# A change to a kernel

A Trainium2 kernel in raw Bass. Each change is traced through the code before it is run; then its result is given, and at the end why.

## The inputs

From the reference program:

~~~python
kernel_name = 'mk_macaron_d1_jaxref_r8_f244ec'
_drawn_inputs = setup_inputs
def setup_inputs(seed: int=0):
    np.random.seed(seed)
    _w = jnp.asarray
    def _L0_attn_setup():
        import jax, jax.numpy as jnp
        import numpy as np
        B, T, D, P, ALPHA, PR = (4, 512, 128, 64, 4, 64)
        key = jax.random.key(seed)
        ks = jax.random.split(key, 9)
        g = lambda k, shape, scale: jax.random.normal(k, shape, jnp.float32) * scale
        return {'x': jax.random.normal(ks[0], (B, T, D), jnp.float32), 'W_toP': g(ks[1], (D, P), D ** (-0.5)), 'W_U': g(ks[2], (D, P, ALPHA), D ** (-0.5)), 'W_F': g(ks[3], (D, P), D ** (-0.5)), 'W_V': g(ks[4], (P, ALPHA), 1.0), 'W_lam': g(ks[5], (P, PR), P ** (-0.5)), 'B_mat': g(ks[6], (P, PR), P ** (-0.5)), 'C_mat': g(ks[7], (PR, P), PR ** (-0.5)), 'W_fromP': g(ks[8], (P, D), P ** (-0.5))}
    _L0_attn_in = _L0_attn_setup()
    def _L0_ffn_setup():
        import jax, jax.numpy as jnp
        import numpy as np
        HIDDEN = 128
        NUM_EXPERTS = 8
        TOP_K = 2
        B, S = (2, 256)
        key = jax.random.key(seed)
        k1, k2, k3, k4, k5 = jax.random.split(key, 5)
        d, dff, E = (HIDDEN, 4 * HIDDEN, NUM_EXPERTS)
        x = jax.random.normal(k1, (B, S, d), dtype=jnp.float32)
        W1 = jax.random.normal(k2, (E, d, dff), dtype=jnp.float32) * (1.0 / np.sqrt(d))
        b1 = jax.random.normal(k3, (E, dff), dtype=jnp.float32) * 0.01
        W2 = jax.random.normal(k4, (E, dff, d), dtype=jnp.float32) * (1.0 / np.sqrt(dff))
        b2 = jax.random.normal(k5, (E, d), dtype=jnp.float32) * 0.01
        return {'x': x, 'W1': W1, 'b1': b1, 'W2': W2, 'b2': b2}
    _L0_ffn_in = _L0_ffn_setup()
    _d = {'L0_attn_x': _L0_attn_in['x'], 'L0_attn_W_toP': _L0_attn_in['W_toP'], 'L0_attn_W_U': _L0_attn_in['W_U'], 'L0_attn_W_F': _L0_attn_in['W_F'], 'L0_attn_W_V': _L0_attn_in['W_V'], 'L0_attn_W_lam': _L0_attn_in['W_lam'], 'L0_attn_B_mat': _L0_attn_in['B_mat'], 'L0_attn_C_mat': _L0_attn_in['C_mat'], 'L0_attn_W_fromP': _L0_attn_in['W_fromP'], 'L0_ffn_W1': _L0_ffn_in['W1'], 'L0_ffn_b1': _L0_ffn_in['b1'], 'L0_ffn_W2': _L0_ffn_in['W2'], 'L0_ffn_b2': _L0_ffn_in['b2']}
    _x0 = _d['L0_attn_x']
    _d['L0_attn_x'] = jax.random.normal(jax.random.fold_in(jax.random.key(seed), 1), (16, 512, 128), dtype=_x0.dtype)
    del _x0
    return _d
def setup_inputs(seed=0):
    import zlib
    import numpy as np
    out = dict(_drawn_inputs(seed))
    spreads = {}
    factors = {'L0_ffn_b1': 8.0, 'L0_ffn_b2': 8.0}
    for name, (base, spread) in spreads.items():
        noise = np.random.default_rng([zlib.crc32(name.encode()), seed]).standard_normal(out[name].shape)
        drawn = base * np.exp(spread * noise) if base else spread * noise
        out[name] = jnp.asarray(drawn.astype(out[name].dtype))
    for name, factor in factors.items():
        out[name] = (out[name] * factor).astype(out[name].dtype)
    return out
~~~

## The kernel

This version passes the check below. Parts that the changes do not touch are left out, as marked.

~~~python
from contextlib import ExitStack
import concourse.bass as bass
from concourse import mybir
F32, F16, I32 = mybir.dt.float32, mybir.dt.float16, mybir.dt.int32
ALU = mybir.AluOpType
ACT = mybir.ActivationFunctionType
AX = mybir.AxisListType
PE_E, ACT_E, DVE_E = mybir.EngineType.PE, mybir.EngineType.Activation, mybir.EngineType.DVE
P = 128
EPS = 1e-5
def macaron_kernel(nc, x, W_toP, W_U, W_F, W_V, W_lam, B_mat, C_mat, W_fromP, W1, b1, W2, b2, out):
    B, T, D = x.shape
    E, _, DFF = W1.shape
    R = W_lam.shape[1]
    NA = W_U.shape[2]
    N = B * T
    NT = N // P
    FT = 256
    SUB = FT // P
    NJ = N // FT + E - 1
    NB = NJ * SUB
    CH = DFF // P
    RW = D + 2
    SLOTS = 4
    LOOPED = (NJ - SLOTS - 3) // SLOTS * SLOTS
    AHEAD, BEHIND = 3, 2
# ... lines 27 to 32 stand in the diff
    x_t = x.rearrange("b (t p) d -> p (b t) d", p=P)
    with ExitStack() as ctx:
        def sb(name, shape, dt=F32):
            return ctx.enter_context(nc.sbuf_tensor(name, shape, dt))
        def sem(name):
            return ctx.enter_context(nc.semaphore(name))
        rows = nc.dram_tensor("rows", [N + 1, RW], F32, kind="Internal").ap()
        x1d = nc.dram_tensor("x1d", [N, D], F32, kind="Internal").ap()
        rows_t = rows[1:N + 1, :].rearrange("(t p) d -> p t d", p=P)
        x1_t = x1d.rearrange("(t p) d -> p t d", p=P)
        ps = ctx.enter_context(nc.psum_tensor("ps", [P, 8, 512], F32))
        H = [ps[:, 2 * e:2 * e + 2, :].rearrange("p a (b n) -> p (a b) n", n=FT) for e in range(2)]
        Y = [ps[:, 4 + k, :].rearrange("p (s n) -> p s n", s=SUB) for k in range(2)]
        XTP = ps[:, 6, 0:FT]
        X = sb("X", [P, NT, RW])
        bn = sb("bn", [P, NT, 6])
        w1s = sb("w1s", [P, E, WS], F16)
        w2s = sb("w2s", [P, E, CH, 2 * P], F16)
        w1r = sb("w1r", [P, E, DFF])
        w2r = sb("w2r", [P, E, CH, D])
        b1r = sb("b1r", [E * CH, P])
        b1t = sb("b1t", [P, E * CH])
        b2r = sb("b2r", [P, E, D])
        b2t = sb("b2t", [P, E, D])
        onehot_b = sb("onehot_b", [P, NT // GRP, P, GRP], F16)
        onehot_a = sb("onehot_a", [P, NT // GRP, NB, GRP], F16)
        iota_rep = sb("iota_rep", [P, P, GRP], F16)
        sq = sb("sq", [P, 4])
        zeros = sb("zeros", [P, RW])
        sq_junk = sb("sq_junk", [P, E * CH])
        sums = sb("sums", [P, 3])
        scl_i = sb("scl_i", [P, 3], I32)
        scl = scl_i[:].bitcast(F32)
        sbit = sb("sbit", [P, 3], I32)
        ident = sb("ident", [P, P])
        ones = sb("ones", [P, P])
        ones16 = sb("ones16", [P, P], F16)
        upper16 = sb("upper16", [P, P], F16)
        ones_row = sb("ones_row", [P, E * NT], F16)
        iota_i = sb("iota_i", [P, P], I32)
        iota_f = sb("iota_f", [P, P])
        tokid_i = sb("tokid_i", [P, NT // GRP, GRP], I32)
        tokid = sb("tokid", [P, NT], F16)
        goff = sb("goff", [P, NT // GRP])
        jstart_i = sb("jstart_i", [P, NJ + 1], I32)
        jstart = sb("jstart", [P, NJ + 1])
        cls_s = sb("cls_s", [P, NT])
        r_i = sb("r_i", [P, NT], I32)
        r_f = sb("r_f", [P, NT])
# ... lines 82 to 88 stand in the diff
        n8_i = sb("n8_i", [P, E], I32)
        pc = sb("pc", [P, E + 1])
        sh8 = sb("sh8", [P, E])
        pos = sb("pos", [P, NT])
        b_h = sb("b_h", [P, NT], F16)
# ... lines 94 to 96 left out
        gm = sb("gm", [P, NT // GRP, NB])
        g_f = sb("g_f", [P, NB])
        s_f = sb("s_f", [P, NB])
# ... lines 100 to 106 left out
        tab_b1 = sb("tab_b1", [P, NJ + 1, 2], I32)
        tab_b2 = sb("tab_b2", [P, NJ + 1], I32)
        l_a = sb("l_a", [P, NT])
        l_b = sb("l_b", [P, NT])
        l_c = sb("l_c", [P, NT])
# ... lines 112 to 117 stand in the diff
        xlo = [sb(f"xlo{k}", [P, FT], F16) for k in range(2)]
        h32 = [sb(f"h32_{e}", [P, CH, FT]) for e in range(2)]
        hhi = [[sb(f"hhi{k}{e}", [P, CH, FT], F16) for e in range(2)] for k in range(2)]
        hlo = [[sb(f"hlo{k}{e}", [P, CH, FT], F16) for e in range(2)] for k in range(2)]
        O = [sb(f"O{k}", [P, SUB, D]) for k in range(SLOTS)]
# ... lines 123 to 131 left out
        wfp = sb("wfp", [R, D])
        wA = sb("wA", [P, 2 * R])
        wB = sb("wB", [P, 2 * R])
        wL = sb("wL", [P, P])
        m1 = sb("m1", [P, D])
        m2 = [sb(f"m2{h}", [P, D]) for h in range(2)]
# ... lines 138 to 144 stand in the diff
        x1_in = [sem(f"x1_in{c}") for c in range(NX)]
        w_in = [sem(f"w_in{i}") for i in range(4)]
        a_in = sem("a_in")
        zero_row = sem("zero_row")
        rows_out = [sem("rows_out0"), sem("rows_out1")]
# ... lines 150 to 153 left out
        sq_done = sem("sq_done")
        sum_pe = sem("sum_pe")
        sum_in = sem("sum_in")
        scale_ready = sem("scale_ready")
        b1_scaled = sem("b1_scaled")
        b1_t = sem("b1_t")
        w1_hi = sem("w1_hi")
        w1_full = sem("w1_full")
        w2_hi = sem("w2_hi")
        w1_split = sem("w1_split")
        w2_split = sem("w2_split")
        b2_ready = sem("b2_ready")
        att_pool = sem("att_pool")
        att_t = sem("att_t")
        att_ts = sem("att_ts")
        att_m = sem("att_m")
# ... lines 170 to 184 stand in the diff
        pool_past = sem("pool_past")
        gath = [sem(f"gath{k}") for k in range(SLOTS)]
        xn_ready = sem("xn_ready")
        xt_ready = sem("xt_ready")
        xhi_ready = sem("xhi_ready")
# ... lines 190 to 200 left out
        mxn = sem("mxn")
        mxt = sem("mxt")
        mev = sem("mev")
        mu = sem("mu")
# ... lines 205 to 209 left out
        mout = sem("mout")
# ... lines 211 to 228 left out
        def steps(eng, r, step, load, last):
# ... lines 230 to 244 left out
            for j in range(SLOTS + LOOPED, last + 1):
# ... lines 246 to 248 left out
        def table(engine, tab, width, top, back=0):
            held = {}
            def load(off, t, n):
# ... lines 252 to 254 left out
                _, vals = nc.values_load_multi_w_load_instructions(
                    tab[0:1, bass.ds(t * (SLOTS * width) + tiles[0] * width, len(tiles) * width)], engines=[engine],
                    min_val=0, max_val=top,
                    skip_runtime_bounds_check_because="the table is worked out from classes clamped to 0 .. E - 1")
                for i, m in enumerate(tiles):
                    held[m] = vals[i * width:(i + 1) * width]
# ... lines 261 to 266 stand in the diff
            link(v.tensor_scalar(tmp, in0, scalar, None, op0))
            return v.tensor_tensor(out, tmp, in1, op1)
        def moments(v, link, t0, n):
            s = slice(t0, t0 + n)
            a, b, c, w, y, yi = (z[:, s] for z in (l_a, l_b, l_c, l_v, l_y, l_i))
            me, qe, mo, qo = (bn[:, s, i] for i in (1, 2, 4, 5))
            v.tensor_tensor(a, me, mo, ALU.add)
            v.tensor_tensor(b, me, mo, ALU.subtract)
            link(v.tensor_tensor(c, qe, qo, ALU.add))
            v.tensor_scalar(X[:, s, D], a, 0.5, None, ALU.mult)
            link(fused(v, link, w, y, b, 0.25, b, ALU.mult, ALU.mult))
            link(fused(v, link, b, c, c, 1.0 / D, w, ALU.mult, ALU.add))
            link(v.tensor_scalar(w, b, EPS, None, ALU.add))
            link(v.tensor_scalar(yi, w.bitcast(I32), -0.5, float(0x5F3759DF), ALU.mult, ALU.add))
            g = yi.bitcast(F32)
            for _ in range(3):
                link(v.tensor_tensor(a, g, g, ALU.mult))
                link(fused(v, link, c, a, a, -0.5, w, ALU.mult, ALU.mult))
                link(fused(v, link, y, c, c, 1.5, g, ALU.add, ALU.mult))
                g = y
            return v.tensor_copy(X[:, s, D + 1], y)
        def class_sum(v, link, t0, n):
            s = slice(t0, t0 + n)
            link(v.tensor_tensor(l_a[:, s], X[:, s, 0], X[:, s, 1], ALU.add))
            link(fused(v, link, l_b[:, s], l_c[:, s], X[:, s, D], -2.0, l_a[:, s], ALU.mult, ALU.add))
            return v.tensor_tensor(cls_s[:, s], l_b[:, s], l_y[:, s], ALU.mult)
        def chain(eng, step_done):
            count = [0]
            def link(ins):
                count[0] += 1
                ins.then_inc(step_done, 1)
                eng.wait_ge(step_done, count[0])
            return link
        @block.sync
# ... lines 301 to 306 stand in the diff
                "p (e d) -> p e d", e=E)).then_inc(w_in[3], 16)
            sp.wait_ge(const_dve, 1)
            sp.dma_start(rows[0:1, :], zeros[0:1, 0:RW]).then_inc(zero_row, 16)
            sp.wait_ge(stats_ready, 1)
            for g in range(2):
                s = slice(g * NT // 2, (g + 1) * NT // 2)
                sp.dma_start(rows_t[:, s, :], X[:, s, :]).then_inc(rows_out[0], 16)
            sp.wait_ge(rows_out[0], 32)
            for k in range(SLOTS):
                sp.wait_ge(scat[k], 16 * SUB * of_slot(k))
            for c in range(NX):
                sp.dma_start(X[:, c * XC:(c + 1) * XC, 0:D], x1_t[:, c * XC:(c + 1) * XC, :]).then_inc(x1_in[c], 16)
            for g in range(NPAIR // 2):
                sp.wait_ge(ln3_ready[g], 1)
                s = slice(2 * g * XC, 2 * (g + 1) * XC)
                sp.dma_start(rows_t[:, s, :], X[:, s, :]).then_inc(rows_out[1], 16)
            sp.wait_ge(rows_out[1], 16 * NPAIR // 2)
            for k in range(SLOTS):
                sp.wait_ge(scat[k], 2 * 16 * SUB * of_slot(k))
        @block.gpsimd
        def _(pool):
            nc.gpsimd.iota(iota_i[:], [[1, P]], base=0, channel_multiplier=0)
            nc.gpsimd.iota(tokid_i[:], [[0, NT // GRP], [P, GRP]], base=1, channel_multiplier=1)
            nc.gpsimd.iota(jstart_i[:], [[FT, NJ + 1]], base=0, channel_multiplier=0).then_inc(const_pool, 1)
# ... lines 331 to 333 left out
            nc.gpsimd.affine_select(out=upper16[:], in_=upper16[:], compare_op=ALU.is_gt, fill=0.0, base=0,
# ... lines 335 to 338 left out
            link(g.tensor_tensor(wu[:], wu[:], wv[:], ALU.mult))
            for a in range(NA):
                ins = g.tensor_tensor(wt[:], wu[:, :, a], (wt if a else wtop)[:], ALU.add)
                if a < NA - 1:
                    link(ins)
            ins.then_inc(att_pool, 1)
            g.tensor_copy(wA[:, R:2 * R], wf[:])
            g.tensor_copy(wB[:, 0:R], wf[:]).then_inc(att_pool, 1)
            def exponent(col, bound):
                link(g.tensor_scalar(sbit[:, col], bound.bitcast(I32), 2.0 ** -23, 60.0, ALU.mult, ALU.max))
                link(g.tensor_scalar(sbit[:, col], sbit[:, col], -0.5, (156.0 + 254.0) / 2 - 0.25, ALU.mult, ALU.add))
            def power(col):
                return g.tensor_scalar(scl_i[:, col], sbit[:, col], 2.0 ** 23, None, ALU.mult)
            c1, c2, c3 = slice(0, 1), slice(1, 2), slice(2, 3)
            pool.wait_ge(sum_in, 1)
            link(g.tensor_scalar(sums[:, c2], sums[:, c2], 4.0, None, ALU.mult))
            link(g.tensor_scalar(sums[:, c1], sums[:, c1], 4.0 * D, None, ALU.mult))
# ... lines 356 to 391 stand in the diff
                        nc.gpsimd.indirect_dma_start(
                            out=G[tile.slot][:, s, :], out_offset=None, in_=rows,
                            in_offset=bass.IndirectOffsetOnAxis(ap=idx[:, s:s + 1], axis=0)).then_inc(gath[tile.slot], 16)
                def scatter(tile, idx):
# ... lines 396 to 400 left out
                def step(tile, loop=False):
                    if tile.off == -1:
                        pool.wait_ge(route_ready, 1 + r)
                        pool.wait_ge(rows_out[r], 32 if r == 0 else 16 * (NPAIR // 2))
# ... lines 405 to 425 left out
        def _(act):
            nc.scalar.dma_start(b1r[:], b1.rearrange("e (c p) -> (e c) p", p=P)).then_inc(w_in[1], 16)
            nc.scalar.dma_start(wtop[:], W_toP).then_inc(a_in, 16)
            nc.scalar.dma_start(wu[:], W_U).then_inc(a_in, 16)
            nc.scalar.dma_start(wv[:], W_V.rearrange("p a -> (p a)")[None, :].to_broadcast([P, R * NA]).rearrange(
# ... lines 431 to 438 left out
            nc.scalar.activation(sq[:, 3:4], zeros[:, 0:1], ACT.Sigmoid)
            act.wait_ge(const_dve, 4)
            nc.scalar.activation(iota_rep[:], iota_f[:].rearrange("p (n a) -> p n a", a=1).to_broadcast([P, P, GRP]),
                                 ACT.Copy).then_inc(iota_ready, 1)
            act.wait_ge(att_t, 1)
            nc.scalar.activation(wtT[:], ps[0:R, 5, 0:P], ACT.Copy)
            nc.scalar.activation(cT2[:, 0:R], ps[0:R, 4, 0:R], ACT.Copy)
            nc.scalar.activation(cT2[:, R:2 * R], ps[0:R, 4, 0:R], ACT.Copy).then_inc(att_ts, 1)
            act.wait_ge(att_m, 1)
            act.wait_ge(att_pool, 2)
            nc.scalar.activation(wA[:, 0:R], ps[:, 3, 0:R], ACT.Copy)
            nc.scalar.activation(wB[:, R:2 * R], ps[:, 3, 0:R], ACT.Copy)
            nc.scalar.activation(m1[:], ps[:, 2, 0:D], ACT.Copy)
            nc.scalar.activation(m2[0][0:R, :], ps[0:R, 5, FT:FT + D], ACT.Copy)
            nc.scalar.activation(m2[1][R:2 * R, :], ps[R:2 * R, 5, FT:FT + D], ACT.Copy).then_inc(att_w, 1)
# ... lines 454 to 475 stand in the diff
                def relu(tile, e):
                    act.wait_ge(h_ready[e], tile.done())
                    if tile.off >= 1:
                        act.wait_ge(lo_done[e], (tile + -1).done())
                    bias = b1t[:, bass.ds(held[tile.off][e], CH)]
                    for c in range(CH):
                        ins = nc.scalar.activation(h32[e][:, c, :], H[e][:, c, :], ACT.Relu,
                                                   bias=bias[:, c:c + 1])
                    ins.then_inc(relu_done[e], 1)
                def step(tile, loop=False):
                    if has(tile, loop, 0):
                        relu(tile, 0)
                    if has(tile, loop, 1):
# ... lines 489 to 492 left out
                        nc.scalar.activation(xhi[nxt.k][:], XTP, ACT.Copy).then_inc(xhi_ready, 1)
                    if has(tile, loop, 0):
# ... lines 495 to 497 left out
                            act.wait_ge(y_ready, (tile + -2).done())
                        nc.scalar.activation(hhi[tile.k][1][:], h32[1][:], ACT.Copy).then_inc(hi_act, 1)
                act.wait_ge(route_ready, 1 + r)
                steps(act, r, step, load, NJ - 1)
# ... lines 502 to 511 stand in the diff
                    act.wait_ge(mlam, q)
                nc.scalar.activation(FG[R:2 * R, :], ps[R:2 * R, 2, :], ACT.Sigmoid)
                nc.scalar.activation(FG[0:R, :], ps[0:R, 3, :], ACT.Sigmoid).then_inc(mfg, 1)
                if q >= 2:
                    act.wait_ge(mscan, q - 1)
                nc.scalar.activation(UU[q % 2][0:R, :], ps[0:R, 2, :], ACT.Copy)
                nc.scalar.activation(UU[q % 2][R:2 * R, :], ps[R:2 * R, 3, :], ACT.Copy).then_inc(muu, 1)
                if q + 1 < NPAIR:
# ... lines 520 to 525 stand in the diff
            pe.wait_ge(const_pool, 2)
            pe.wait_ge(const_dve, 3)
            pe.wait_ge(w_in[1], 16)
            nc.tensor.transpose(ps[:, 6, FT:FT + E * CH], b1r[:], ident[0:E * CH, 0:E * CH]).then_inc(b1_t, 1)
            pe.wait_ge(att_pool, 1)
            nc.tensor.transpose(ps[0:R, 5, 0:P], wt[:], ident[:])
            nc.tensor.transpose(ps[0:R, 4, 0:R], cm[:], ident[0:R, 0:R]).then_inc(att_t, 1)
            pe.wait_ge(att_ts, 1)
# ... lines 534 to 554 stand in the diff
            def ffn(r):
                held, load = table(PE_E, tab_w[:].rearrange("p j e -> p (j e)"), 2, (E - 1) * WS, back=1)
                w1v = w1s[:].rearrange("p e f -> p (e f)")
                w2v = w2s[:].rearrange("p e c f -> p (e c f)")
                def layer1(tile, e):
# ... lines 560 to 562 left out
                    for c in range(CH):
                        hi = w1v[:, bass.ds(held[tile.off][e] + c * P, P)]
                        lo = w1v[:, bass.ds(held[tile.off][e] + DFF + c * P, P)]
# ... lines 566 to 568 left out
                        ins = nc.tensor.matmul(o, lo, xhi[tile.k][:], start=False, stop=True)
                    ins.then_inc(h_ready[e], 1)
                def layer2(tile, e):
# ... lines 572 to 574 left out
                    for c in range(CH):
                        w = w2v[:, bass.ds(held[tile.off][e] + c * 2 * P, 2 * P)]
                        wh = w2v[:, bass.ds(held[tile.off][e] + c * 2 * P, P)]
                        for s in range(SUB):
                            tok = slice(s * P, (s + 1) * P)
# ... lines 580 to 582 left out
                            ins = nc.tensor.matmul(Y[tile.k][:, s, 0:P], hlo[tile.k][e][:, c, tok], wh, start=False,
                                                   stop=(e == 1 and c == CH - 1), skip_group_check=True)
                    if e == 1:
                        ins.then_inc(y_ready, 1)
                def step(tile, loop=False):
# ... lines 588 to 590 left out
                    if nxt:
# ... lines 592 to 594 left out
                        for s in range(SUB):
                            ins = nc.tensor.transpose(XTP[:, s * P:(s + 1) * P], xn[:, s, :], ident[:])
                        ins.then_inc(xt_ready, 1)
# ... lines 598 to 606 left out
            pe.wait_ge(w1_split, 1)
            pe.wait_ge(w2_split, 1)
            ffn(0)
            def xpose(q):
                pe.wait_ge(mxn, q + 1)
                if q >= 1:
                    pe.wait_ge(mev, q)
                for u in range(XC):
                    ins = nc.tensor.transpose(ps[:, u // 4, (u % 4) * P:(u % 4 + 1) * P], XN[q % 2][:, u, :], ident[:])
                ins.then_inc(mxt, 1)
            def outp(q):
                pe.wait_ge(mscan, q + 1)
                if q >= 1:
                    pe.wait_ge(mx2, q)
# ... lines 621 to 627 stand in the diff
            xpose(0)
            for q in range(NPAIR):
                pe.wait_ge(mev, q + 1)
# ... lines 631 to 638 stand in the diff
                if q >= 1:
                    pe.wait_ge(msig, q)
                nc.tensor.matmul(ps[:, 4, :], wL[:], FG[:], start=True, stop=True).then_inc(mlam, 1)
                if q >= 1:
                    outp(q - 1)
            outp(NPAIR - 1)
# ... lines 645 to 647 left out
        def _(dve):
            v = nc.vector
            link = chain(dve, dve_step)
            def row_stats(c):
                for t in range(c * XC, (c + 1) * XC):
                    ins = v.bn_stats(bn[:, t, :], X[:, t, 0:D])
                return ins
            v.memset(zeros[:], 0.0)
            v.memset(wL[:], 0.0).then_inc(const_dve, 1)
            v.memset(ident[:], 1.0)
            v.memset(upper16[:], 1.0).then_inc(const_dve, 1)
            v.memset(ones[:], 1.0)
            v.memset(ones16[:], 1.0)
            v.memset(ones_row[:], 1.0)
# ... lines 662 to 667 stand in the diff
                v.memset(goff[:, g:g + 1], float(g * GRP * P))
            v.memset(goff[:, 0:1], 0.0).then_inc(const_dve, 1)
            dve.wait_ge(const_pool, 1)
            v.tensor_copy(iota_f[:], iota_i[:]).then_inc(const_dve, 1)
            v.tensor_copy(jstart[:], jstart_i[:])
            link(v.tensor_copy(tokid[:], tokid_i[:].rearrange("p g t -> p (g t)")))
            for c in range(NX):
                dve.wait_ge(x_in[c], 16)
                ins = row_stats(c)
            link(ins)
            moments(v, link, 0, NT).then_inc(stats_ready, 1)
            dve.wait_ge(stats_ready, 1)
            link(class_sum(v, link, 0, NT))
            def sort(r):
                link(v.tensor_copy(r_i[:], cls_s[:]))
                link(v.tensor_copy(r_f[:], r_i[:]))
                v.tensor_tensor(r_a[:], r_f[:], cls_s[:], ALU.is_gt)
                link(v.tensor_tensor(r_b[:], r_f[:], cls_s[:], ALU.is_lt))
                v.scalar_tensor_tensor(out=l_a[:], in0=cls_s[:], scalar=0.0, in1=r_a[:], op0=ALU.is_ge, op1=ALU.mult)
                link(v.scalar_tensor_tensor(out=l_b[:], in0=cls_s[:], scalar=0.0, in1=r_b[:], op0=ALU.is_lt,
                                            op1=ALU.mult))
                link(v.tensor_tensor(r_a[:], r_f[:], l_a[:], ALU.subtract))
                link(v.tensor_tensor(r_i[:], r_a[:], l_b[:], ALU.add))
                link(v.tensor_scalar(r_i[:], r_i[:], E - 1, None, ALU.bitwise_and))
                link(v.tensor_copy(r_f[:], r_i[:]))
                v.tensor_tensor(oh[:], r_f[:, None, :].to_broadcast([P, E, NT]),
# ... lines 694 to 703 stand in the diff
                link(v.tensor_scalar(n8_i[:], n8_i[:], 8, 8, ALU.arith_shift_right, ALU.arith_shift_left))
# ... lines 705 to 711 stand in the diff
                link(v.tensor_reduce(pos[:], posv[:].rearrange("p e t -> p t e"), AX.X, ALU.add))
                link(v.tensor_copy(r_i[:], pos[:]))
                v.tensor_scalar(a_i[:], r_i[:], 7, None, ALU.arith_shift_right)
                link(v.tensor_scalar(b_i[:], r_i[:], P - 1, None, ALU.bitwise_and))
                v.tensor_copy(a_h[:], a_i[:])
                link(v.tensor_copy(b_h[:], b_i[:]))
                if r == 0:
                    dve.wait_ge(iota_ready, 1)
                for g in range(NT // GRP):
# ... lines 721 to 730 stand in the diff
                                    ALU.is_equal).then_inc(sel_b, 1)
                link(v.tensor_tensor(tcmp[:], jstart[:].rearrange("p (j a) -> p j a", a=1).to_broadcast([P, NJ + 1, E]),
                                     pc[:, None, 1:E + 1].to_broadcast([P, NJ + 1, E]), ALU.is_ge))
                link(v.tensor_reduce(tcls[:], tcmp[:], AX.X, ALU.add))
                link(v.tensor_scalar(tcls[:], tcls[:], float(E - 1), None, ALU.min))
                link(v.tensor_scalar(tcl1[:], tcls[:], float(E - 1), -float(E), ALU.is_ge, ALU.mult))
                link(v.scalar_tensor_tensor(out=tcl1[:], in0=tcls[:], scalar=1.0, in1=tcl1[:], op0=ALU.add, op1=ALU.add))
                for col, (src, by) in enumerate(((tcls, WS), (tcl1, WS), (tcls, CH), (tcl1, CH), (tcls, D))):
                    ins = v.tensor_scalar(tabf[:, col, :], src[:], float(by), None, ALU.mult)
                link(ins)
                v.tensor_copy(tab_w[:], tabf[:, 0:2, :].rearrange("p c j -> p j c"))
                v.tensor_copy(tab_b1[:], tabf[:, 2:4, :].rearrange("p c j -> p j c"))
# ... lines 743 to 751 stand in the diff
                link(v.tensor_scalar(s_f[:], g_f[:], 0.0, float(2 * N + 1), ALU.is_equal, ALU.mult))
                v.scalar_tensor_tensor(out=places[:, AHEAD + BEHIND:, SUB:2 * SUB], in0=g_f[:].rearrange("p (j s) -> p j s", s=SUB),
                                       scalar=-1.0, in1=s_f[:].rearrange("p (j s) -> p j s", s=SUB), op0=ALU.add,
                                       op1=ALU.add).then_inc(route_ready, 1)
            sort(0)
            dve.wait_ge(w2_hi, 1)
            v.scalar_tensor_tensor(out=w2s[:, :, :, P:2 * P], in0=w2r[:], scalar=scl[:, 1:2], in1=w2s[:, :, :, 0:P],
                                   op0=ALU.mult, op1=ALU.subtract).then_inc(w2_split, 1)
            dve.wait_ge(b2_ready, 1)
            dve.wait_ge(scale_ready, 3)
            def ffn(r):
                held, load = table(DVE_E, tab_b2[:], 1, (E - 1) * D)
                b2v = b2t[:].rearrange("p e d -> p (e d)")
                def normalise(tile):
# ... lines 766 to 768 left out
                    for s in range(SUB):
                        g = G[tile.slot]
                        ins = v.tensor_scalar(xn[:, s, :], g[:, s, 0:D], g[:, s, D:D + 1], g[:, s, D + 1:D + 2],
                                              ALU.subtract, ALU.mult)
                    ins.then_inc(xn_ready, 1)
                def step(tile, loop=False):
# ... lines 775 to 782 left out
                    if has(tile, loop, 1):
                        dve.wait_ge(xhi_ready, nxt.done())
                        v.tensor_tensor(xlo[nxt.k][:], XTP, xhi[nxt.k][:], ALU.subtract).then_inc(xlo_ready, 1)
                    if has(tile, loop, 0):
                        dve.wait_ge(hi_dve, tile.done())
                        v.tensor_tensor(hlo[tile.k][0][:], h32[0][:], hhi[tile.k][0][:],
                                        ALU.subtract).then_inc(lo_done[0], 1)
                        if tile.off >= SLOTS:
                            dve.wait_ge(scat[tile.slot], (tile + -SLOTS).moved())
                        for s in range(SUB):
                            ins = v.tensor_tensor(O[tile.slot][:, s, :], G[tile.slot][:, s, 0:D],
                                                  b2v[:, bass.ds(held[tile.off][0], D)], ALU.add)
                        ins.then_inc(res_done, 1)
                    if has(tile, loop, 2):
                        normalise(tile + 2)
                    if tile.off >= 1:
# ... lines 799 to 801 left out
                        v.scalar_tensor_tensor(out=o, in0=Y[prev.k][:, :, 0:P], scalar=scl[:, 2:3], in1=o, op0=ALU.mult,
                                               op1=ALU.add).then_inc(y_half, 1)
                        dve.wait_ge(y_half, prev.done())
                        v.scalar_tensor_tensor(out=o, in0=Y[prev.k][:, :, P:2 * P], scalar=scl[:, 2:3], in1=o,
                                               op0=ALU.mult, op1=ALU.add).then_inc(o_ready, 1)
                    if has(tile, loop, 0):
                        dve.wait_ge(hi_act, tile.done())
                        v.tensor_tensor(hlo[tile.k][1][:], h32[1][:], hhi[tile.k][1][:],
# ... lines 810 to 829 stand in the diff
                    s = slice(q * XC + 4 * h, q * XC + 4 * h + 4)
                    ins = v.tensor_tensor(X[:, s, 0:D], X[:, s, 0:D],
                                          ps[:, 5 + h, :].rearrange("p (t d) -> p t d", d=D), ALU.add)
                ins.then_inc(mx2, 1)
                dve.wait_ge(mx2, q + 1)
                ins = row_stats(q)
# ... lines 836 to 846 stand in the diff
                if q >= 2:
# ... lines 848 to 859 stand in the diff
            class_sum(v, link, 2 * last * XC, 2 * XC).then_inc(ln3_ready[last], 1)
            for g in range(last + 1):
                dve.wait_ge(ln3_ready[g], 1)
            sort(1)
            ffn(1)
# ... lines 865 to 882 left out
~~~

## The check

Each version is built for the chip and then run in the instruction-level simulator with its race detector on. The run must end, and the outputs must be finite and agree with the reference within bounds. A version can fail by a data race, a semaphore race, a deadlock, NaN or inf, wrong values, a read of memory that it has not written, or a refusal by the build. The simulator fills memory that was never written with NaN and refuses most reads of bytes that still belong to an earlier tile.

## Change 1, to the kernel above

~~~diff
--- before.py
+++ after.py
@@ -27,6 +27,8 @@
     XC = 8
     NX = NT // XC
     NPAIR = B // 2
+    GROUPS2 = ((0, 1), (1, 1)) + tuple((q, 2) for q in range(2, NPAIR, 2))
+    group2 = [g for g, (_, n) in enumerate(GROUPS2) for _ in range(n)]
     GRP = 16
     WS = CH * 2 * P
     assert D == P and T == 4 * P and N // 2 >= 2048 and NJ % 2 == 1 and XC * P == 2 * T
@@ -82,7 +84,7 @@
         r_a = sb("r_a", [P, NT])
         r_b = sb("r_b", [P, NT])
         oh = sb("oh", [P, E, NT], F16)
-        cum = sb("cum", [P, E * NT])
+        cum = sb("cum", [P, 1 + E * NT])
         posv = sb("posv", [P, E, NT])
         t8 = sb("t8", [P, E + 1])
         n8 = sb("n8", [P, E])
@@ -112,6 +114,7 @@
         l_v = sb("l_v", [P, NT])
         l_i = sb("l_i", [P, NT], I32)
         l_y = sb("l_y", [P, NT])
+        nmr = sb("nmr", [P, NT])
         G = [sb(f"G{k}", [P, SUB, RW]) for k in range(SLOTS)]
         xn = sb("xn", [P, SUB, D])
         xhi = [sb(f"xhi{k}", [P, FT], F16) for k in range(2)]
@@ -138,7 +141,10 @@
         pool1 = w1r[:].rearrange("p e f -> p (e f)")
         pool2 = w2r[:].rearrange("p e c d -> p (e c d)")
         XN = [pool2[:, k * XC * D:(k + 1) * XC * D].rearrange("p (t d) -> p t d", d=D) for k in range(2)]
-        XT = [pool2[:, (2 + k) * XC * D:(3 + k) * XC * D].rearrange("p (h t) -> p h t", h=2) for k in range(2)]
+        NXT = 3
+        pool3 = onehot_b[:].rearrange("p g n t -> p (g n t)").bitcast(F32)
+        XT = [z.rearrange("p (h t) -> p h t", h=2) for z in (
+            pool2[:, 2 * XC * D:3 * XC * D], pool2[:, 3 * XC * D:4 * XC * D], pool3[:, 0:XC * D])]
         FG = pool1[:, 0:T]
         UU, LAM, SS = ([pool1[:, (1 + 2 * i + k) * T:(2 + 2 * i + k) * T] for k in range(2)] for i in range(3))
         x_in = [sem(f"x_in{c}") for c in range(NX)]
@@ -170,15 +176,14 @@
         att_w = sem("att_w")
         iota_ready = sem("iota_ready")
         stats_ready = sem("stats_ready")
-        bn2_done = sem("bn2_done")
-        ln2_ready = [sem(f"ln2_ready{g}") for g in range(NPAIR // 2)]
+        ln2_ready = [sem(f"ln2_ready{g}") for g in range(len(GROUPS2))]
         bn3_done = sem("bn3_done")
         ln3_ready = [sem(f"ln3_ready{g}") for g in range(NPAIR // 2)]
         oh_ready = sem("oh_ready")
         rank_ready = sem("rank_ready")
         sel_a = sem("sel_a")
         sel_b = sem("sel_b")
-        sel_tok = sem("sel_tok")
+        tok_by = [sem("tok_by_pool"), sem("tok_by_dve")]
         perm_ready = sem("perm_ready")
         route_ready = sem("route_ready")
         idx_staged = sem("idx_staged")
@@ -261,6 +266,7 @@
             return held, load
         def has(tile, loop, ahead):
             return loop or 0 <= tile.off + ahead < NJ
+        tok_pool = (0, 2)
         def fused(v, link, out, tmp, in0, scalar, in1, op0, op1):
             if v is nc.vector:
                 return v.scalar_tensor_tensor(out=out, in0=in0, scalar=scalar, in1=in1, op0=op0, op1=op1)
@@ -301,6 +307,7 @@
         def _(sp):
             for c in range(NX):
                 sp.dma_start(X[:, c * XC:(c + 1) * XC, 0:D], x_t[:, c * XC:(c + 1) * XC, :]).then_inc(x_in[c], 16)
+            sp.wait_ge(x_in[NX // 2], 16)
             sp.dma_start(w1r[:], W1.rearrange("e d f -> d e f")).then_inc(w_in[0], 16)
             sp.dma_start(w2r[:], W2.rearrange("e (c p) d -> p e c d", p=P)).then_inc(w_in[2], 16)
             sp.dma_start(b2r[:], b2.rearrange("e d -> (e d)")[None, :].to_broadcast([P, E * D]).rearrange(
@@ -356,36 +363,30 @@
             link(g.tensor_tensor(sums[:, c1], sums[:, c1], sums[:, c2], ALU.add))
             exponent(c1, sums[:, c1])
             power(c1).then_inc(scale_ready, 1)
-            pool.wait_ge(w1_full, 1)
-            g.tensor_tensor(w1s[:, :, DFF:2 * DFF], w1r[:], w1s[:, :, 0:DFF], ALU.subtract).then_inc(w1_split, 1)
-            pool.wait_ge(w_in[3], 16)
-            g.tensor_tensor(b2t[:, 0:E - 1, :], b2r[:, 0:E - 1, :], b2r[:, 1:E, :], ALU.add)
-            link(g.tensor_tensor(b2t[:, E - 1, :], b2r[:, E - 1, :], b2r[:, 0, :], ALU.add))
-            g.tensor_scalar(b2t[:], b2t[:], 0.25, None, ALU.mult).then_inc(b2_ready, 1)
             pool.wait_ge(sum_in, 2)
             exponent(c2, sums[:, c3])
             power(c2).then_inc(scale_ready, 1)
             link(g.tensor_tensor(sbit[:, c3], sbit[:, c1], sbit[:, c2], ALU.add))
             link(g.tensor_scalar(sbit[:, c3], sbit[:, c3], -1.0, 3.0 * 127.0 - 2.0, ALU.mult, ALU.add))
             power(c3).then_inc(scale_ready, 1)
+            pool.wait_ge(w_in[3], 16)
+            g.tensor_tensor(b2t[:, 0:E - 1, :], b2r[:, 0:E - 1, :], b2r[:, 1:E, :], ALU.add)
+            link(g.tensor_tensor(b2t[:, E - 1, :], b2r[:, E - 1, :], b2r[:, 0, :], ALU.add))
+            g.tensor_scalar(b2t[:], b2t[:], 0.25, None, ALU.mult).then_inc(b2_ready, 1)
+            pool.wait_ge(w1_full, 1)
+            g.tensor_tensor(w1s[:, :, DFF:2 * DFF], w1r[:], w1s[:, :, 0:DFF], ALU.subtract).then_inc(w1_split, 1)
             def middle():
-                def second(g2):
-                    pool.wait_ge(bn2_done, g2)
-                    moments(g, link, 2 * g2 * XC, 2 * XC).then_inc(ln2_ready[g2], 1)
-                second(1)
                 for g3 in range(NPAIR // 2 - 1):
-                    if g3 + 2 < NPAIR // 2:
-                        second(g3 + 2)
                     pool.wait_ge(bn3_done, g3 + 1)
                     link(moments(g, link, 2 * g3 * XC, 2 * XC))
                     class_sum(g, link, 2 * g3 * XC, 2 * XC).then_inc(ln3_ready[g3], 1)
             for r in range(2):
                 if r == 1:
                     middle()
-                for k in range(NT // GRP if r == 1 else 0):
+                for k in range(tok_pool[r]):
                     pool.wait_ge(sel_a, k + 1)
                     g.tensor_tensor(onehot_a[:, k], onehot_a[:, k], tokid[:, None, k * GRP:(k + 1) * GRP].to_broadcast(
-                        [P, NB, GRP]), ALU.mult).then_inc(sel_tok, 1)
+                        [P, NB, GRP]), ALU.mult).then_inc(tok_by[0], 1)
                 dst = x1d if r == 0 else out.rearrange("b t d -> (b t) d")
                 def gather(tile, idx):
                     for s in range(SUB):
@@ -454,22 +455,20 @@
             act.wait_ge(b1_t, 1)
             nc.scalar.activation(sq_junk[:], ps[:, 6, FT:FT + E * CH], ACT.Square, accum_out=sq[:, 1:2])
             act.wait_ge(w_in[0], 16)
-            nc.scalar.activation(w1s[:, :, 0:DFF], w1r[:], ACT.Square,
-                                 accum_out=sq[:, 0:1]).then_inc(sq_done, 1)
+            nc.scalar.activation(w1s[:, :, 0:DFF], w1r[:], ACT.Square, accum_out=sq[:, 0:1]).then_inc(sq_done, 1)
+            act.wait_ge(w_in[2], 16)
+            nc.scalar.activation(w2s[:, :, :, 0:P], w2r[:], ACT.Square, accum_out=sq[:, 2:3]).then_inc(sq_done, 1)
             act.wait_ge(sum_pe, 1)
             nc.scalar.activation(sums[:, 0:2], ps[:, 6, 0:2], ACT.Copy).then_inc(sum_in, 1)
+            act.wait_ge(sum_pe, 2)
+            nc.scalar.activation(sums[:, 2:3], ps[:, 6, 2:3], ACT.Copy).then_inc(sum_in, 1)
             act.wait_ge(scale_ready, 1)
             nc.scalar.activation(w1s[:, :, 0:DFF], w1r[:], ACT.Identity, scale=scl[:, 0:1]).then_inc(w1_hi, 1)
             act.wait_ge(w1_hi, 1)
             nc.scalar.activation(w1r[:], w1r[:], ACT.Identity, scale=scl[:, 0:1]).then_inc(w1_full, 1)
-            nc.scalar.activation(b1t[:], ps[:, 6, FT:FT + E * CH], ACT.Identity, scale=scl[:, 0:1]).then_inc(b1_scaled, 1)
-            act.wait_ge(w_in[2], 16)
-            nc.scalar.activation(w2s[:, :, :, 0:P], w2r[:], ACT.Square,
-                                 accum_out=sq[:, 2:3]).then_inc(sq_done, 1)
-            act.wait_ge(sum_pe, 2)
-            nc.scalar.activation(sums[:, 2:3], ps[:, 6, 2:3], ACT.Copy).then_inc(sum_in, 1)
             act.wait_ge(scale_ready, 2)
             nc.scalar.activation(w2s[:, :, :, 0:P], w2r[:], ACT.Identity, scale=scl[:, 1:2]).then_inc(w2_hi, 1)
+            nc.scalar.activation(b1t[:], ps[:, 6, FT:FT + E * CH], ACT.Identity, scale=scl[:, 0:1]).then_inc(b1_scaled, 1)
             act.wait_ge(b1_scaled, 1)
             def ffn(r):
                 held, load = table(ACT_E, tab_b1[:].rearrange("p j e -> p (j e)"), 2, (E - 1) * CH)
@@ -502,10 +501,20 @@
             ffn(0)
             def evac(q):
                 act.wait_ge(mxt, q + 1)
+                if q >= NXT:
+                    act.wait_ge(mout, q - NXT + 1)
+                nc.scalar.activation(XT[q % NXT][:], ps[:, 0:2, :], ACT.Copy).then_inc(mev, 1)
+            def norm(q):
+                act.wait_ge(ln2_ready[group2[q]], 1)
                 if q >= 2:
-                    act.wait_ge(mout, q - 1)
-                nc.scalar.activation(XT[q % 2][:], ps[:, 0:2, :], ACT.Copy).then_inc(mev, 1)
+                    act.wait_ge(mxt, q - 1)
+                for u in range(XC):
+                    t = q * XC + u
+                    ins = nc.scalar.activation(XN[q % 2][:, u, :], X[:, t, 0:D], ACT.Identity,
+                                               bias=nmr[:, t:t + 1], scale=X[:, t, D + 1:D + 2])
+                ins.then_inc(mxn, 1)
             evac(0)
+            norm(1)
             for q in range(NPAIR):
                 act.wait_ge(mu, q + 1)
                 if q >= 1:
@@ -520,6 +529,8 @@
                     evac(q + 1)
                 act.wait_ge(mlam, q + 1)
                 nc.scalar.activation(LAM[q % 2][:], ps[:, 4, :], ACT.Sigmoid).then_inc(msig, 1)
+                if q + 2 < NPAIR:
+                    norm(q + 2)
             ffn(1)
         @block.tensor
         def _(pe):
@@ -534,21 +545,24 @@
             nc.tensor.matmul(ps[:, 3, 0:R], wtT[:], bm[:], start=True, stop=True)
             nc.tensor.matmul(ps[:, 2, 0:D], wtT[:], wfp[:], start=True, stop=True)
             nc.tensor.matmul(ps[:, 5, FT:FT + D], cT2[:], wfp[:], start=True, stop=True).then_inc(att_m, 1)
-            pe.wait_ge(sq_done, 1)
-            nc.tensor.matmul(ps[:, 6, 0:2], ones[:], sq[:, 0:2], start=True, stop=True).then_inc(sum_pe, 1)
             def sort(r):
                 pe.wait_ge(oh_ready, r + 1)
                 o = oh[:].rearrange("p e t -> p (e t)")
                 nc.tensor.matmul(ps[:, 0, :], upper16[:], o, start=True, stop=True)
                 nc.tensor.matmul(ps[:, 1, :], ones16[:], o, start=True, stop=True).then_inc(rank_ready, 1)
                 if r == 0:
+                    pe.wait_ge(sq_done, 1)
+                    nc.tensor.matmul(ps[:, 6, 0:2], ones[:], sq[:, 0:2], start=True, stop=True).then_inc(sum_pe, 1)
                     pe.wait_ge(sq_done, 2)
                     nc.tensor.matmul(ps[:, 6, 2:3], ones[:], sq[:, 2:3], start=True, stop=True).then_inc(sum_pe, 1)
                 for t in range(NT):
                     g, u = t // GRP, t % GRP
                     if u == 0:
                         pe.wait_ge(sel_b, r * (NT // GRP) + g + 1)
-                        pe.wait_ge(sel_tok, r * (NT // GRP) + g + 1)
+                        if g < tok_pool[r]:
+                            pe.wait_ge(tok_by[0], g + 1)
+                        else:
+                            pe.wait_ge(tok_by[1], r * (NT // GRP) + g + 1 - tok_pool[r])
                     ins = nc.tensor.matmul(ps[:, 7, g * NB:(g + 1) * NB], onehot_b[:, g, :, u], onehot_a[:, g, :, u],
                                            start=(t == 0), stop=(t == NT - 1), skip_group_check=True)
                 ins.then_inc(perm_ready, 1)
@@ -621,7 +635,7 @@
                 for h in range(2):
                     for u in range(4):
                         o = ps[:, 5 + h, u * P:(u + 1) * P]
-                        nc.tensor.matmul(o, XT[q % 2][:, h, u * P:(u + 1) * P], m1[:], start=True, stop=False)
+                        nc.tensor.matmul(o, XT[q % NXT][:, h, u * P:(u + 1) * P], m1[:], start=True, stop=False)
                         ins = nc.tensor.matmul(o, SS[q % 2][:, u * P:(u + 1) * P], m2[h][:], start=False, stop=True)
                 ins.then_inc(mout, 1)
             pe.wait_ge(att_w, 1)
@@ -631,8 +645,8 @@
                 if q >= 1:
                     pe.wait_ge(muu, q)
                     pe.wait_ge(mfg, q)
-                nc.tensor.matmul(ps[:, 2, :], wA[:], XT[q % 2][:, 0, :], start=True, stop=True)
-                nc.tensor.matmul(ps[:, 3, :], wB[:], XT[q % 2][:, 1, :], start=True, stop=True).then_inc(mu, 1)
+                nc.tensor.matmul(ps[:, 2, :], wA[:], XT[q % NXT][:, 0, :], start=True, stop=True)
+                nc.tensor.matmul(ps[:, 3, :], wB[:], XT[q % NXT][:, 1, :], start=True, stop=True).then_inc(mu, 1)
                 if q + 1 < NPAIR:
                     xpose(q + 1)
                 pe.wait_ge(mfg, q + 1)
@@ -662,6 +676,7 @@
             v.memset(m2[0][R:2 * R, :], 0.0)
             v.memset(m2[1][0:R, :], 0.0)
             v.memset(t8[:, 0:1], 0.0)
+            v.memset(cum[:, 0:1], 0.0)
             v.memset(pc[:, 0:1], 0.0)
             v.memset(places[:], 0)
             for g in range(1, NT // GRP):
@@ -694,10 +709,10 @@
                                 iota_f[:, 0:E].rearrange("p (e a) -> p e a", a=1).to_broadcast([P, E, NT]),
                                 ALU.is_equal).then_inc(oh_ready, 1)
                 dve.wait_ge(rank_ready, r + 1)
-                link(v.tensor_tensor_scan(cum[:], ones_row[:], ps[:, 1, :], 0.0, ALU.mult, ALU.add))
-                cum3 = cum[:].rearrange("p (e t) -> p e t", e=E)
+                link(v.tensor_tensor_scan(cum[:, 1:], ones_row[:], ps[:, 1, :], 0.0, ALU.mult, ALU.add))
+                cum3 = cum[:, 1:].rearrange("p (e t) -> p e t", e=E)
                 posf = posv[:].rearrange("p e t -> p (e t)")
-                v.tensor_tensor(posf, cum[:], ps[:, 0, :], ALU.add)
+                v.tensor_tensor(posf, cum[:, 0:E * NT], ps[:, 0, :], ALU.add)
                 link(v.tensor_copy(t8[:, 1:E + 1], cum3[:, :, NT - 1]))
                 link(v.tensor_tensor(n8[:], t8[:, 1:E + 1], t8[:, 0:E], ALU.subtract))
                 link(v.tensor_scalar(n8_i[:], n8[:], float(FT - 1), None, ALU.add))
@@ -705,7 +720,6 @@
                 link(v.tensor_copy(n8[:], n8_i[:]))
                 link(v.tensor_tensor_scan(pc[:, 1:E + 1], ones_row[:, 0:E], n8[:], 0.0, ALU.mult, ALU.add))
                 link(v.tensor_tensor(sh8[:], pc[:, 0:E], t8[:, 0:E], ALU.subtract))
-                link(v.tensor_tensor(posf, posf, ps[:, 1, :], ALU.subtract))
                 link(v.tensor_tensor(posv[:], posv[:], sh8[:].rearrange("p (e a) -> p e a", a=1).to_broadcast([P, E, NT]),
                                      ALU.add))
                 link(v.tensor_tensor(posv[:], posv[:], oh[:], ALU.mult))
@@ -721,10 +735,10 @@
                     s = slice(g * GRP, (g + 1) * GRP)
                     ins = v.tensor_tensor(onehot_a[:, g], iota_rep[:, 0:NB, :], a_h[:, None, s].to_broadcast([P, NB, GRP]),
                                           ALU.is_equal)
-                    if r == 0:
+                    if g >= tok_pool[r]:
                         link(ins)
                         v.tensor_tensor(onehot_a[:, g], onehot_a[:, g], tokid[:, None, s].to_broadcast([P, NB, GRP]),
-                                        ALU.mult).then_inc(sel_tok, 1)
+                                        ALU.mult).then_inc(tok_by[1], 1)
                     else:
                         ins.then_inc(sel_a, 1)
                     v.tensor_tensor(onehot_b[:, g], iota_rep[:], b_h[:, None, s].to_broadcast([P, P, GRP]),
@@ -743,9 +757,8 @@
                 v.tensor_copy(tab_b2[:], tabf[:, 4, :])
                 dve.wait_ge(perm_ready, r + 1)
                 gp = ps[:, 7, 0:NT // GRP * NB].rearrange("p (g n) -> p g n", n=NB)
-                link(v.tensor_scalar(gm[:], gp, 0.0, None, ALU.is_gt))
-                link(v.tensor_tensor(gm[:], gm[:], goff[:].rearrange("p (g a) -> p g a", a=1).to_broadcast([P, NT // GRP, NB]),
-                                     ALU.mult))
+                link(v.scalar_tensor_tensor(out=gm[:], in0=gp, scalar=0.0, in1=goff[:].rearrange(
+                    "p (g a) -> p g a", a=1).to_broadcast([P, NT // GRP, NB]), op0=ALU.is_gt, op1=ALU.mult))
                 link(v.tensor_tensor(gm[:], gm[:], gp, ALU.add))
                 link(v.tensor_reduce(g_f[:], gm[:].rearrange("p g n -> p n g"), AX.X, ALU.add))
                 v.tensor_copy(places[:, 0:NJ, 0:SUB], g_f[:].rearrange("p (j s) -> p j s", s=SUB))
@@ -810,20 +823,16 @@
                                         ALU.subtract).then_inc(lo_done[1], 1)
                 steps(dve, r, step, load, NJ)
             ffn(0)
-            def stats2(g):
-                for c in (2 * g, 2 * g + 1):
+            def ln2(g):
+                q, n = GROUPS2[g]
+                for c in range(q, q + n):
                     dve.wait_ge(x1_in[c], 16)
                     ins = row_stats(c)
-                return ins
-            def norm(q):
-                dve.wait_ge(ln2_ready[q // 2], 1)
-                if q >= 2:
-                    dve.wait_ge(mxt, q - 1)
-                for u in range(XC):
-                    t = q * XC + u
-                    ins = v.tensor_scalar(XN[q % 2][:, u, :], X[:, t, 0:D], X[:, t, D:D + 1], X[:, t, D + 1:D + 2],
-                                          ALU.subtract, ALU.mult)
-                ins.then_inc(mxn, 1)
+                link(ins)
+                link(moments(v, link, q * XC, n * XC))
+                s = slice(q * XC, (q + n) * XC)
+                v.scalar_tensor_tensor(out=nmr[:, s], in0=X[:, s, D], scalar=-1.0, in1=X[:, s, D + 1], op0=ALU.mult,
+                                       op1=ALU.mult).then_inc(ln2_ready[g], 1)
             def add_out(q):
                 dve.wait_ge(mout, q + 1)
                 for h in range(2):
@@ -836,11 +845,14 @@
                 if q % 2:
                     ins.then_inc(bn3_done, 1)
             last = NPAIR // 2 - 1
-            link(stats2(0))
-            moments(v, link, 0, 2 * XC).then_inc(ln2_ready[0], 1)
-            stats2(1).then_inc(bn2_done, 1)
-            norm(0)
-            norm(1)
+            ln2(0)
+            dve.wait_ge(ln2_ready[0], 1)
+            for t in range(XC):
+                ins = v.tensor_scalar(XN[0][:, t, :], X[:, t, 0:D], X[:, t, D:D + 1], X[:, t, D + 1:D + 2],
+                                      ALU.subtract, ALU.mult)
+            ins.then_inc(mxn, 1)
+            ln2(1)
+            ln2(2)
             for q in range(NPAIR):
                 dve.wait_ge(msig, q + 1)
                 dve.wait_ge(muu, q + 1)
@@ -848,12 +860,11 @@
                     dve.wait_ge(mout, q - 1)
                 v.tensor_tensor_scan(SS[q % 2][:], LAM[q % 2][:], UU[q % 2][:], 0.0, ALU.mult,
                                      ALU.add).then_inc(mscan, 1)
-                if q + 2 < NPAIR:
-                    norm(q + 2)
-                if q % 2 == 0 and q // 2 + 2 <= last:
-                    stats2(q // 2 + 2).then_inc(bn2_done, 1)
                 if q >= 1:
                     add_out(q - 1)
+                if q >= 1 and group2[q] + 1 < len(GROUPS2) and group2[q] != group2[q - 1]:
+                    if group2[q] + 1 > 2:
+                        ln2(group2[q] + 1)
             add_out(NPAIR - 1)
             dve.wait_ge(bn3_done, last + 1)
             link(moments(v, link, 2 * last * XC, 2 * XC))
~~~

### Trace

1. The hunks, in diff order.
 - `GROUPS2`/`group2` are added. With B=16: NT=64, NX=8, NPAIR=8, NJ=39, NB=78. Groups are (0,1),(1,1),(2,2),(4,2),(6,2), and `group2`=[0,1,2,2,3,3,4,4].
 - `cum` grows to 513 columns; `nmr` [P,64] is new. `XT` becomes three buffers, the third in `onehot_b`.
 - `bn2_done` goes; `ln2_ready` has five entries; `sel_tok` becomes `tok_by[0..1]`; `tok_pool=(0,2)`.
 - SP waits for `x_in[4]` before the weights.
 - Pool: the `w1s` split and `b2t` move behind the scales; second moments go; it makes two token products in round 1.
 - ACT: the w2 Square moves before the sums copies, and `b1t` after `w2_hi`; `evac` uses `NXT`; a new `norm` runs there.
 - PE: the first sum matmul (bank 6) moves into `sort(0)`; new `tok_by` waits; `q % NXT`.
 - DVE: shifted scan, fused `gm`, `ln2`, new loop tail.

2. Is the shifted `cum` the same sum? The scan writes `cum[:, 1:]`, and `v.memset(cum[:, 0:1], 0.0)` fills column 0. So `cum[:, 0:512]` is the exclusive prefix, equal to the old inclusive prefix minus `ps[:, 1, :]`, whose subtraction was removed. `t8` still reads the inclusive last column, since `cum3` views `cum[:, 1:]`. `posf` takes one PSUM input, which VectorE allows. The fused `gm` computes (gp > 0)*goff, again with one PSUM input.

3. Token counts. Round 0: DVE does g=0..3, so `tok_by[1]` reaches 4, and PE waits 1..4. Round 1: g=0,1 raise `sel_a` to 1,2; Pool answers on `tok_by[0]` with 1,2, and PE waits g+1. For g=2,3 PE waits 4+g+1-2 = 5,6, while DVE brings `tok_by[1]` to 6. Each semaphore has one incrementing engine, so the counts hold.

4. Third `XT`. `onehot_b` holds 4*128*16 fp16 = 16384 bytes per partition; `pool3[:, 0:1024]` uses 4096. It is used at q=2 and q=5. Round 0 PE reads end before `perm_ready`, then DVE raises `route_ready`, on which ACT waits before `ffn(0)`. Round 1 rewrites `onehot_b` only after `add_out(7)` has waited for mout 8, past `outp(5)`. `evac(q)` for q=3 waits mout 1, for q=7 mout 5: exactly `outp(q-3)` done. That is the last reader of the buffer.

5. Could `mxn`, now incremented by two engines, be met wrongly? DVE gives the first increment. ACT's `norm(1)` follows `evac(0)`, which waits mxt 1 from `xpose(0)`, which itself waits mxn 1. The DVE increment therefore always comes first. Later ones are ACT's alone.

6. `norm(q)` writes `XN[q % 2]` after mxt >= q-1, so `xpose(q-2)` has finished. It reads `nmr` and `X[.., D+1]` after `ln2_ready[group2[q]]`. Its X rows are overwritten by `add_out(q)` only through mxn, xpose, mout. The form rstd*x + (-mean*rstd) matches the old subtract and multiply.

7. Does `ln2` cover every group without a cycle? Groups 0,1,2 are issued before the loop; q=2 issues `ln2(3)` and q=4 issues `ln2(4)`; q=6 gives 5, out of range. ACT's `norm(4)` stands after `msig` at q=2. DVE's q=2 needs msig 3, muu 3 and mout 2, all obtainable before that norm. `norm(6)` at q=4 repeats it. Scratch columns of `ln2(3)` (32..47) are disjoint from Pool's g3=0 (0..15). No cycle appears.

8. Startup progress. ACT waits sum_pe 1; PE's matmul waits oh_ready 1 from DVE, and `iota_ready` is already given earlier on ACT. PE then needs sq_done 1 and 2, both before ACT's wait. Pool gets sum_in 1 and 2, gives the scales, then waits `w1_full`, which needs only scale_ready 1. This runs through.

9. PSUM bank 6 under the new order. Before, ACT issued `sums[:, 0:2]` from `ps[:, 6, 0:2]`, then `b1t` from bank 6, and only afterwards the w2 Square that gives sq_done 2, on which PE's matmul to `ps[:, 6, 2:3]` waits. ScalarE is strict FIFO, so both reads were behind that increment. Now the Square with sq_done 2 comes first, then `act.wait_ge(sum_pe, 1)` and the read. PE does matmul one (sum_pe 1), waits sq_done 2, and writes column 2 of bank 6.

10. Does anything order that ACT read against PE's second matmul? PE's waits are oh_ready, sq_done 1 and sq_done 2; none follows the read, and `sum_in` goes to Pool only. If sum_pe 1 comes early, completion of the Square releases both the ACT read and the PE write together. If late, PE's two matmuls run back to back while ACT reads. The bytes differ (columns 0:2 against column 2), but all 128 partitions of one bank are involved. The Trainium skill's PSUM page says a TensorE write and a ScalarE read in one bank and quadrant collide even at disjoint columns, and that they must be guarded by bank.

11. A second place: `b1t` reads `ps[:, 6, FT:FT+32]` after `w2_hi`. PE enters `ffn(0)` on `w1_split` and `w2_split`; the latter hangs on `w2_hi`, which precedes the `b1t` read. The first `XTP` transpose writes bank 6 columns 0:256. The printed waits no longer order the two; lines of the PE step are left out. It is less tight in time than step 10.

12. Remaining: `b2t` and the `w1s` split keep their waits, and DVE and PE wait for `b2_ready`, `w1_split`. The new ACT operands are fp32 [P,1] scale and bias, legal. `nmr` and `cum` add 260 bytes.

13. Data flow, counts and addresses hold. The fault met first is the unordered bank 6 pair, the ACT sums read against the second PE sum matmul, possible on either arrival order; `b1t` against `XTP` is next. The forecast is a data race by PSUM bank conflict. The doubt is whether the detector judges by bank or by bytes, since by bytes nothing overlaps.

Verdict before the run: it fails with a data race (chance of passing: 42 in 100).

### Result

The version failed with a data race.

~~~text
PsumBankConflict: PSUM bank conflict (core 0): PE WRITE(ps) and the earlier Activation READ(ps) both use PSUM bank 6, partitions 0-31, and nothing orders them: the earlier instruction is Activation instruction #24 and engine PE is only synchronized with Activation instructions through #23.
Prior Instruction I-826 : ACT Activation wait:S[sum_pe]>=1 out=[dt.float32@sums_set:[[3, 128], [1, 2]]] in=[dt.float32@ps_set+3072:[[4096, 128], [1, 2]], 0, 1, 0] func=ActivationFunctionType.Copy  update:S[sum_in]++1
Current Instruction I-2535 :  PE Matmult wait:S[sq_done]>=2 out=[dt.float32@ps_set+3074:[[4096, 128], [1, 1]]] in=[dt.float32@sq_set+2:[[4, 128], [1, 1]], dt.float32@ones_set:[[128, 128], [1, 128]]] start_tensor_calc=True stop_tensor_calc=True tile_size=(128, 128) tile_position=(0, 0)  update:S[sum_pe]++1
~~~

## Trying a fix

Steps 9 and 10 found it: I-826 is the `sums[:, 0:2]` read, I-2535 the second sum matmul on bank 6. A repair needs a PE wait on `sum_in`. Step 11's `b1t` read against `XTP` likely lacks order too, so PE waits on `b1_scaled`.

~~~diff
--- before.py
+++ after.py
@@ -555,4 +555,5 @@
                     nc.tensor.matmul(ps[:, 6, 0:2], ones[:], sq[:, 0:2], start=True, stop=True).then_inc(sum_pe, 1)
                     pe.wait_ge(sq_done, 2)
+                    pe.wait_ge(sum_in, 1)
                     nc.tensor.matmul(ps[:, 6, 2:3], ones[:], sq[:, 2:3], start=True, stop=True).then_inc(sum_pe, 1)
                 for t in range(NT):
@@ -621,4 +622,5 @@
             pe.wait_ge(w1_split, 1)
             pe.wait_ge(w2_split, 1)
+            pe.wait_ge(b1_scaled, 1)
             ffn(0)
             def xpose(q):
~~~

`sum_in` reaches 1 only when ACT's read of columns 0:2 ends, and that read needs only `sum_pe` 1, which PE has already given, so no cycle forms. `b1_scaled` needs only the scales, the two sums and ACT's earlier work, all before PE enters `ffn(0)`. Both counts have ACT as their one incrementer. The remaining risk is a later fault in the attention loop that this early stop hid, such as the ACT `norm` or the third `XT`; tracing their waits found none. Chance of passing: 85 in 100.

The patched version passed the check.

The passing run confirms that the two waits leave no conflict for the detector to report; it was not run on a chip. `pe.wait_ge(sum_in, 1)` cures the named fault, since it puts the second sum matmul after ACT's read of bank 6. It is not the only repair: issuing the `sums[:, 0:2]` copy before the w2 Square would order the pair through `sq_done` again, as before the change. The `b1_scaled` wait rests partly on left-out lines of the PE step, and no run tested it alone. Issuing `b1t` before the `w2_hi` activation would be another place to mend that pair.

## Why change 1 failed

The deciding rule, in the Trainium skill's PSUM page, is bank and partition quadrant, not bytes: a TensorE write beside a ScalarE read collides even at disjoint columns. Before the change ACT issued both early bank 6 reads ahead of the w2 Square, so `pe.wait_ge(sq_done, 2)` also ordered PE behind them.

A run on a chip would be harmed if the two overlap: the PSUM page says colliding reads mostly return wrong data, with error 1004.

The trace in hindsight. The forecast was right, and steps 9 and 10 decided it. The doubt in step 13, "whether the detector judges by bank or by bytes", is settled: by bank, with the quadrant's partitions named.

Step 11 pairs the `b1t` read with the first `XTP` transpose. It rested on left-out PE lines, and no run reported that pair. The patched version orders it too, by the wait on `b1_scaled`, so its pass does not show whether that wait was needed.

Step 9 says that both reads "were behind that increment". They stood ahead of it in ACT's order, which is why a wait on the increment covered them; the step's conclusion holds.

To carry over. When an instruction carrying a semaphore increment is moved earlier on an engine, list the PSUM accesses it used to follow, reads and writes alike, and check by bank and quadrant that another engine's access released by that increment is still ordered after them.
